# Far-edge packing redistributed over Vector, Scalar and GpSimd, with new batch sizes, a new key encoding and target copies moved to Vector

A Trainium2 kernel in raw Bass, reviewed for correctness before it was run.

## The reference

~~~python
import numpy as np
import jax
import jax.numpy as jnp
def _softmax(x, axis=-1):
    return jax.nn.softmax(x, axis=axis)
def _gelu(x):
    return jax.nn.gelu(x, approximate=True)
def _silu(x):
    return jax.nn.silu(x)
def _sigmoid(x):
    return jax.nn.sigmoid(x)
def _layernorm(x, axis=-1, eps=1e-05):
    m = jnp.mean(x, axis=axis, keepdims=True)
    v = jnp.var(x, axis=axis, keepdims=True)
    return (x - m) / jnp.sqrt(v + eps)
def _scatter_add(tgt, idx, src, axis=0):
    return tgt.at[idx].add(src)
def _segment_sum(src, seg, n):
    return jax.ops.segment_sum(src, seg, n)
kernel_name = 'mk_gnn_preln_d1_gnn_r64_d26a28'
def setup_inputs(seed: int=0):
    np.random.seed(seed)
    _w = jnp.asarray
    def _rec_inputs():
        import jax
        import jax.numpy as jnp
        _gk = jax.random.key(seed)
        x = -0.0001006 + 1 * jax.random.normal(jax.random.fold_in(_gk, 1), (100000, 96), jnp.float32)
        _s = jax.random.randint(jax.random.fold_in(_gk, 2), (25000,), 0, 100000, jnp.int32)
        _d = jax.random.randint(jax.random.fold_in(_gk, 3), (25000,), 0, 100000, jnp.int32)
        _loop = jnp.arange(100000, dtype=jnp.int32)
        src = jnp.concatenate([_s, _d, _loop])
        dst = jnp.concatenate([_d, _s, _loop])
        _o = jnp.argsort(dst, stable=True)
        src = src[_o]
        dst = dst[_o]
        return (x, src, dst)
    x, src, dst = _rec_inputs()
    def _L0_gnn_setup():
        import jax, jax.numpy as jnp
        import numpy as np
        N_NODES = 50000
        N_EDGES = 12500
        D_IN = 96
        D_OUT = 96
        key = jax.random.key(seed)
        k1, k2, k3, k4 = jax.random.split(key, 4)
        x = jax.random.normal(k1, (N_NODES, D_IN), dtype=jnp.float32)
        edge_index = jax.random.randint(k2, (2, N_EDGES), 0, N_NODES, dtype=jnp.int64)
        W = jax.random.normal(k3, (D_IN, D_OUT), dtype=jnp.float32) * (1.0 / np.sqrt(D_IN))
        b = jax.random.normal(k4, (D_OUT,), dtype=jnp.float32) * 0.01
        return {'x': x, 'edge_index': edge_index, 'W': W, 'b': b}
    _L0_gnn_all = _L0_gnn_setup()
    _L0_gnn_in = {k: v for k, v in _L0_gnn_all.items() if k in ('W', 'b')}
    del _L0_gnn_all
    return {'x': x, 'src': src, 'dst': dst, 'L0_gnn_W': _L0_gnn_in['W'], 'L0_gnn_b': _L0_gnn_in['b']}
def reference(x, src, dst, L0_gnn_W, L0_gnn_b):
    import jax
    import jax.numpy as jnp
    def _L0_gnn_ref(x, edge_index, W, b):
        import jax, jax.numpy as jnp
        import numpy as np
        N_NODES = 50000
        N_EDGES = 12500
        D_IN = 96
        D_OUT = 96
        num_nodes = x.shape[0]
        src, dst = (edge_index[0], edge_index[1])
        messages = x[src] @ W + b
        out = jax.ops.segment_sum(messages, dst, num_segments=num_nodes)
        deg = jax.ops.segment_sum(jnp.ones((dst.shape[0],), dtype=x.dtype), dst, num_segments=num_nodes)
        deg = jnp.clip(deg, 1.0, None)
        return out / deg[:, None]
    edge_index = jnp.stack([src, dst])
    h = jnp.maximum(_layernorm(x, axis=-1), 0.0)
    x = x + _L0_gnn_ref(h, edge_index, L0_gnn_W, L0_gnn_b)
    return x
_drawn_inputs = setup_inputs
def setup_inputs(seed=0):
    import zlib
    import numpy as np
    out = dict(_drawn_inputs(seed))
    spreads = {}
    factors = {'L0_gnn_b': 7.199}
    for name, (base, spread) in spreads.items():
        noise = np.random.default_rng([zlib.crc32(name.encode()), seed]).standard_normal(out[name].shape)
        drawn = base * np.exp(spread * noise) if base else spread * noise
        out[name] = jnp.asarray(drawn.astype(out[name].dtype))
    for name, factor in factors.items():
        out[name] = (out[name] * factor).astype(out[name].dtype)
    return out
~~~

## The kernel before

This version passed the check below.

Parts that the change does not touch are left out, as marked.

~~~python
from contextlib import ExitStack
import concourse.bass as bass
from concourse import mybir
ALU = mybir.AluOpType
ACT = mybir.ActivationFunctionType
AX = mybir.AxisListType
F32 = mybir.dt.float32
I32 = mybir.dt.int32
P = 128
EPS = 1e-5
KEEP = mybir.dt.float32
SEG_ROWS = 125
SEGS = 12
SEG = 100
CAP = 56
ROUNDS = CAP // 8
BATCH = 4
SPREAD = 3
SRC_BITS = 17
TILES = 3
WINDOW = TILES * P
SLOTS = 2
GROUP = 4
SKIP = 56
DVE_COPY = 1
RING = 3
TABLE_ROWS = 88
EDGE_ROWS = 120
NODE_ROWS = 125
def gnn_layer(nc, x, src, dst, W, b, out):
    N, D = x.shape
    E = src.shape[0]
    A = D + 1
    FAR = E - N
    assert SEG_ROWS * SEGS * SEG == E and N < 1 << SRC_BITS and SEG << SRC_BITS < 1 << 24
    STEP = GROUP * WINDOW
    STEPS = -(-N // STEP)
    BACK = STEPS * STEP - N
    WINDOWS = STEPS * GROUP
    BLOCKS = WINDOWS // TABLE_ROWS
    BLOCK_STEPS = TABLE_ROWS // GROUP
    assert BLOCKS * TABLE_ROWS == WINDOWS and STEPS % RING == 0
    PACKED = SLOTS * P
    LIST_ROWS = 126 * 400
    assert LIST_ROWS >= FAR + PACKED + 1
    GT = GROUP * TILES
    GS = GROUP * SLOTS
    LN = GT + GS
    LATE = P - SKIP
    EDGE_TILES = E // EDGE_ROWS
    NODE_TILES = N // NODE_ROWS
    assert EDGE_TILES * EDGE_ROWS == E and NODE_TILES * NODE_ROWS == N
    with ExitStack() as ctx:
        def sb(name, shape, dt=F32):
            return ctx.enter_context(nc.sbuf_tensor(name, shape, dt))
        def sem(name):
            return ctx.enter_context(nc.semaphore(name))
        ps = ctx.enter_context(nc.psum_tensor("ps", [P, 8, 512], F32))
# ... lines 59 to 107 left out
        def early_sb(name, shape, dt=F32):
            return early.enter_context(nc.sbuf_tensor(name, shape, dt))
        packed = [nc.dram_tensor(f"packed{i}", [LIST_ROWS, 2], F32).ap() for i in range(SPREAD)]
# ... lines 111 to 114 left out
        far = early_sb("far", [SEG_ROWS, SEGS * SEG])
        ahead = early_sb("ahead", [SEG_ROWS, SEGS * SEG], I32)
        rev_pos = early_sb("rev_pos", [SEG_ROWS, SEG])
        found = early_sb("found", [SEG_ROWS, SEGS, CAP])
        found_i = early_sb("found_i", [SEG_ROWS, SEGS, CAP], I32)
        part_i = early_sb("part_i", [SEG_ROWS, 2, SEGS, CAP], I32)
        valid = early_sb("valid", [SEG_ROWS, SEGS, CAP])
        slot_no = early_sb("slot_no", [SEG_ROWS, CAP])
        tgt = early_sb("tgt", [SEG_ROWS, SEGS, CAP])
        pairs = early_sb("pairs", [SEG_ROWS, SEGS, CAP, 2])
        heads = early_sb("heads", [SEG_ROWS, SEGS + 3])
        head_no = early_sb("head_no", [SEG_ROWS, SEGS + 3])
        rank = early_sb("rank", [SEG_ROWS, SEGS + 3])
# ... lines 128 to 149 left out
        next_set = sem("next_set")
        next_loaded = sem("next_loaded")
        cleared = [sem(f"cleared{i}") for i in range(SPREAD)]
        rank_ready = sem("rank_ready")
        tests_ready = sem("tests_ready")
        tests_summed = sem("tests_summed")
        pairs_ready = sem("pairs_ready")
        scattered = sem("scattered")
        heads_ready = sem("heads_ready")
        ahead_ready = sem("ahead_ready")
        far_found = sem("far_found")
        counted = sem("counted")
        summed = sem("summed")
# ... lines 163 to 176 left out
        acc_dram = nc.dram_tensor("acc_dram", [N + P, A], F32).ap()
# ... lines 178 to 233 left out
        def _(sp):
# ... lines 235 to 282 left out
            with sp.If(edges_broken(sp) != 0):
# ... lines 284 to 290 left out
                with sp.Fori(0, NODE_TILES) as i:
                    sp.dma_start(n_acc[:, :], acc_dram[bass.ds(i * NODE_ROWS, NODE_ROWS), :]).then_inc(n_in, 16)
                    sp.dma_start(n_x[:, :], x[bass.ds(i * NODE_ROWS, NODE_ROWS), :]).then_inc(n_in, 16)
                    sp.wait_ge(n_done, i + 1)
                    sp.dma_start(out[bass.ds(i * NODE_ROWS, NODE_ROWS), :], n_out[:, :]).then_inc(n_stored, 16)
                    sp.wait_ge(n_stored, i * 16 + 16)
                    sp.sem_inc(sp_gate, 1)
# ... lines 298 to 300 left out
        def _(pool):
            C = 0
            def link(ins):
                nonlocal C
                C += 1
                ins.then_inc(p_chain, 1)
            link(pool.memset(ident[:, :], 0.0))
            link(pool.iota(head_no[:, :], [[SEG, SEGS + 3]], base=0, channel_multiplier=SEGS * SEG,
                           allow_small_or_imprecise_dtypes=True))
            link(pool.iota(rev_pos[:, :], [[-1, SEG]], base=SEG - 1, channel_multiplier=0,
                           allow_small_or_imprecise_dtypes=True))
            link(pool.iota(base[:, :], [[TABLE_ROWS, BLOCKS]], base=0, channel_multiplier=1,
                           allow_small_or_imprecise_dtypes=True))
            pool.wait_ge(p_chain, C)
            pool.affine_select(out=ident[:, :], in_=ident[:, :], compare_op=ALU.not_equal, fill=1.0,
                               base=0, pattern=[[-1, P]], channel_multiplier=1).then_inc(c_pool, 1)
            pool.tensor_scalar(rev_pos[:, :], rev_pos[:, :], float(1 << SRC_BITS), 1.0, ALU.mult,
                               ALU.add).then_inc(c_pool, 1)
            link(pool.tensor_scalar(late[:, :], base[:, :], float(WINDOWS - GROUP), float(-BACK), ALU.is_ge, ALU.mult))
            pool.wait_ge(p_chain, C)
            link(pool.tensor_scalar(base[:, :], base[:, :], float(WINDOW), None, ALU.mult))
            pool.wait_ge(p_chain, C)
            link(pool.tensor_tensor(base[:, :], base[:, :], late[:, :], ALU.add))
            pool.wait_ge(p_chain, C)
            pool.tensor_scalar(base_less[:, :], base[:, :], -0.5, None, ALU.add).then_inc(c_pool, 1)
            pool.wait_ge(dst_loaded, 16)
            pool.tensor_tensor(ahead[:, 0:SEGS * SEG - 1], e_dst[:, 0:SEGS * SEG - 1], e_dst[:, 1:SEGS * SEG],
                               ALU.subtract).then_inc(ahead_ready, 1)
            pool.wait_ge(next_loaded, 16)
            pool.tensor_tensor(ahead[:, SEGS * SEG - 1:], e_dst[:, SEGS * SEG - 1:], e_next[:, 0:1],
                               ALU.subtract).then_inc(ahead_ready, 1)
            pool.iota(own_rows[:, :], [[CAP, SEGS // SPREAD], [0, SPREAD]], base=0,
                      channel_multiplier=LIST_ROWS // 126, allow_small_or_imprecise_dtypes=True).then_inc(c_pool, 1)
            pool.iota(slot_no[:, :], [[1, CAP]], base=0, channel_multiplier=0,
                      allow_small_or_imprecise_dtypes=True).then_inc(c_pool, 1)
            pool.iota(node_no[:, :, :], [[1, TILES], [TILES, P]], base=0, channel_multiplier=0,
                      allow_small_or_imprecise_dtypes=True).then_inc(c_pool, 1)
            pool.iota(node_late[:, :], [[1, LATE * TILES]], base=TILES * SKIP, channel_multiplier=0,
                      allow_small_or_imprecise_dtypes=True).then_inc(c_pool, 1)
            link(pool.memset(later[:, :], 1.0))
            pool.wait_ge(p_chain, C)
            pool.affine_select(out=later[:, :], in_=later[:, :], compare_op=ALU.is_gt, fill=0.0,
                               base=0, pattern=[[1, P]], channel_multiplier=-1).then_inc(c_pool, 1)
            pool.iota(dump_row[:, :], [[0, 1]], base=N, channel_multiplier=1,
                      allow_small_or_imprecise_dtypes=True).then_inc(c_pool, 1)
            pool.wait_ge(chunk_ready, 1)
            for g in range(BLOCKS):
                pool.indirect_dma_start(out=chunk_dst[:, g, :], out_offset=None,
                                        in_=dst.rearrange("(c e) -> c e", e=SEG),
                                        in_offset=bass.IndirectOffsetOnAxis(ap=chunk_i[:, g:g + 1], axis=0)
                                        ).then_inc(chunk_loaded, 16)
            pool.wait_ge(rank_ready, 1)
            for i in range(SPREAD):
                pool.wait_ge(cleared[i], 16)
            for j in range(SEGS):
                if j % BATCH == 0:
                    pool.wait_ge(pairs_ready, 2 * (j // BATCH + 1))
                pool.indirect_dma_start(out=packed[j % SPREAD],
                                        out_offset=bass.IndirectOffsetOnAxis(ap=rank_i[:, j:j + 1], axis=0),
                                        in_=pairs[:, j].rearrange("p c k -> p (c k)"),
                                        in_offset=None).then_inc(scattered, 16)
            pool.wait_ge(scattered, 16 * SEGS)
            pool.wait_ge(start_ready, 1)
            for g in range(BLOCKS):
                for i in range(SPREAD):
                    pool.indirect_dma_start(out=wpairs[:, g, i, :], out_offset=None, in_=packed[i],
                                            in_offset=bass.IndirectOffsetOnAxis(ap=start_i[:, g:g + 1], axis=0)
                                            ).then_inc(wpairs_loaded[g], 16)
            def indices(s, r):
                pool.tensor_copy(far_i[:, r, :], src_table[:, bass.ds(s, 1), :].rearrange("p o t -> p (o t)")
                                 ).then_inc(idx_ready, 1)
            pool.wait_ge(table_ready, 1)
            indices(0, 0)
            def body(it, first, last):
                for r in range(RING):
                    s = it * RING + r
# ... lines 377 to 379 left out
                    if first and r == 1:
                        pool.wait_ge(table_ready, BLOCKS)
                    indices(s + 1, (r + 1) % RING)
                    if not first:
# ... lines 384 to 392 left out
            with pool.If(edges_broken(pool) != 0):
                pool.wait_ge(g_cleared, 16 * 101)
                with pool.Fori(0, EDGE_TILES) as i:
# ... lines 396 to 405 left out
                    pool.indirect_dma_start(out=acc_dram,
                                            out_offset=bass.IndirectOffsetOnAxis(ap=gi_put[:, 0:1], axis=0),
                                            in_=g_new[:, :], in_offset=None).then_inc(g_put, 16)
                    pool.wait_ge(g_put, i * 16 + 16)
                    pool.sem_inc(pool_gate, 1)
# ... lines 411 to 413 left out
        def _(dve):
            C = 0
# ... lines 416 to 421 left out
            dve.memset(e_next[:, 0:1], float(N)).then_inc(next_set, 1)
            dve.memset(e_next[:, 1:3], float(-10 * N)).then_inc(next_set, 1)
            dve.memset(zeros[:, :], 0.0).then_inc(c_dve, 1)
            link(dve.memset(Waug[:, D:A], 0.0))
# ... lines 426 to 432 left out
            link(dve.memset(tgt_table[:, STEPS:, :], 0.0))
            def own_statistics(it, r):
                rows = x_in[:, r].rearrange("p w (t d) -> p d (w t)", d=D)
                for k in range(0, GT, 2):
# ... lines 437 to 443 left out
            link(dve.tensor_copy(heads[:, SEGS:], e_next[:, :]))
            dve.tensor_copy(heads[:, 0:SEGS], dst_seg[:, :, 0]).then_inc(heads_ready, 1)
            dve.wait_ge(heads_ready, 1)
            dve.wait_ge(c_pool, 2)
            settle()
            link(dve.tensor_tensor(rank[:, :], head_no[:, :], heads[:, :], ALU.subtract))
# ... lines 450 to 456 left out
            dve.scalar_tensor_tensor(out=far[:, :], in0=ahead[:, :], scalar=0.0, in1=far[:, :], op0=ALU.is_equal,
                                     op1=ALU.max).then_inc(far_found, 1)
            link(dve.tensor_tensor(gap[:, 0], rank[:, 1:SEGS + 1], rank[:, 0:SEGS], ALU.subtract))
            link(dve.tensor_tensor(gap[:, 1], rank[:, SPREAD:SEGS + SPREAD], rank[:, 0:SEGS], ALU.subtract))
# ... lines 461 to 463 left out
            settle()
            link(dve.tensor_scalar(gap[:, 0], gap[:, 0], float(CAP), None, ALU.is_gt))
            link(dve.tensor_scalar(gap[:, 1], gap[:, 1], float(CAP), None, ALU.is_lt))
            dve.wait_ge(c_dve, 6)
            settle()
            dve.tensor_reduce(faults[0:SEG_ROWS, 1:3], gap[:, :, :], AX.X, ALU.add).then_inc(tests_ready, 1)
            def pack(j0):
                replaced = {}
                for k in range(ROUNDS):
                    taken = {}
                    for j in range(j0, j0 + BATCH):
                        if k > 0:
                            dve.wait_ge(d_chain, replaced[j])
                        link(dve.max(found[:, j, 8 * k:8 * k + 8], key[:, j, :]))
                        taken[j] = C
                    if k < ROUNDS - 1:
                        for j in range(j0, j0 + BATCH):
                            dve.wait_ge(d_chain, taken[j])
                            link(dve.match_replace(out=key[:, j, :], in_to_replace=found[:, j, 8 * k:8 * k + 8],
                                                   in_values=key[:, j, :], imm_value=0.0))
                            replaced[j] = C
            def unpack(j0):
                J = slice(j0, j0 + BATCH)
                settle()
                link(dve.tensor_scalar(found_i[:, J], found[:, J], -1.0, None, ALU.add))
                link(dve.tensor_tensor(tgt[:, J],
                                       heads[:, J].rearrange("p (s o) -> p s o", o=1).to_broadcast([SEG_ROWS, BATCH, CAP]),
                                       slot_no.rearrange("p (o c) -> p o c", o=1).to_broadcast([SEG_ROWS, BATCH, CAP]),
                                       ALU.subtract))
                link(dve.tensor_scalar(valid[:, J], found[:, J], 0.5, None, ALU.is_gt))
                settle()
                link(dve.tensor_scalar(part_i[:, 0, J], found_i[:, J], (1 << SRC_BITS) - 1, None, ALU.bitwise_and))
                link(dve.tensor_scalar(part_i[:, 1, J], found_i[:, J], SRC_BITS, None, ALU.arith_shift_right))
                settle()
                dve.tensor_tensor(pairs[:, J, :, 0], part_i[:, 0, J], valid[:, J], ALU.mult).then_inc(pairs_ready, 1)
                link(dve.scalar_tensor_tensor(out=tgt[:, J], in0=tgt[:, J], scalar=float(SEG - 1), in1=part_i[:, 1, J],
                                              op0=ALU.add, op1=ALU.subtract))
                settle()
                dve.tensor_tensor(pairs[:, J, :, 1], tgt[:, J], valid[:, J], ALU.mult).then_inc(pairs_ready, 1)
            pack(0)
            dve.wait_ge(counted, BLOCKS)
            link(dve.tensor_scalar(chunk[:, :], sign_sum[:, :], 0.5, SEG_ROWS * SEGS / 2.0 - 1.0, ALU.mult, ALU.add))
            dve.wait_ge(tests_summed, 1)
            dve.wait_ge(c_pool, 5)
            link(dve.tensor_reduce(fine[:, 0:1], ps[0:SEG_ROWS, 3, 0:3], AX.X, ALU.add))
            link(dve.tensor_scalar(fine[:, 1:2], ps[0:SEG_ROWS, 3, 9:10], float(FAR), None, ALU.is_equal))
            link(dve.tensor_tensor(rank[:, 0:SEGS], rank[:, 0:SEGS], own_rows[:, :], ALU.subtract))
            settle()
            dve.tensor_scalar(chunk_i[:, :], chunk[:, :], 0.0, None, ALU.max).then_inc(chunk_ready, 1)
            link(dve.tensor_scalar(chunk[:, :], chunk[:, :], 0.0, None, ALU.max))
            link(dve.scalar_tensor_tensor(out=fine[:, 2:3], in0=fine[:, 0:1], scalar=0.0, in1=fine[:, 1:2],
                                          op0=ALU.is_equal, op1=ALU.mult))
            settle()
            dve.scalar_tensor_tensor(out=rank_i[:, :], in0=rank[:, 0:SEGS], scalar=fine[:, 2:3], in1=own_rows[:, :],
                                     op0=ALU.mult, op1=ALU.add).then_inc(rank_ready, 1)
            unpack(0)
            for j in range(BATCH, SEGS, BATCH):
                pack(j)
                unpack(j)
            dve.wait_ge(chunk_loaded, 16 * BLOCKS)
            for g in range(BLOCKS):
                link(dve.tensor_scalar(below_c[:, g, :], chunk_dst[:, g, :], base[:, g:g + 1], None, ALU.is_lt))
            settle()
            link(dve.tensor_reduce(start[:, :], below_c[:, :, :], AX.X, ALU.add))
            settle()
            link(dve.scalar_tensor_tensor(out=start[:, :], in0=chunk[:, :], scalar=float(SEG), in1=start[:, :],
                                          op0=ALU.mult, op1=ALU.add))
            settle()
            link(dve.tensor_tensor(start[:, :], start[:, :], base[:, :], ALU.subtract))
            settle()
            link(dve.tensor_scalar(start[:, :], start[:, :], 0.0, float(FAR), ALU.max, ALU.min))
            settle()
            dve.tensor_copy(start_i[:, :], start[:, :]).then_inc(start_ready, 1)
            own_statistics(0, 0)
            for g in range(BLOCKS):
                dve.wait_ge(wpairs_loaded[g], 16 * SPREAD)
                link(dve.tensor_tensor(wpairs[:, g, 0], wpairs[:, g, 0], wpairs[:, g, 1], ALU.add))
                settle()
                link(dve.tensor_tensor(wpairs[:, g, 0], wpairs[:, g, 0], wpairs[:, g, 2], ALU.add))
                settle()
                got = wpairs[:, g, 0].rearrange("p (c k) -> p k c", k=2)
                link(dve.tensor_scalar(wedge[:, g, 0, :], got[:, 0, :], 0.0, float(N - 1), ALU.max, ALU.min))
                link(dve.tensor_scalar(wedge[:, g, 1, :], got[:, 1, :], base[:, g:g + 1], None, ALU.subtract))
                link(dve.tensor_scalar(wtest[:, g, 0:1], start[:, g:g + 1], float(FAR - PACKED), None, ALU.is_lt))
                link(dve.tensor_scalar(wtest[:, g, 1:2], start[:, g:g + 1], float(FAR - P), None, ALU.is_lt))
                settle()
                link(dve.scalar_tensor_tensor(out=faults[0:TABLE_ROWS, 3 + 2 * g:4 + 2 * g],
                                              in0=wedge[:, g, 1, PACKED:PACKED + 1], scalar=float(WINDOW),
                                              in1=wtest[:, g, 0:1], op0=ALU.is_lt, op1=ALU.mult))
                link(dve.scalar_tensor_tensor(out=faults[0:TABLE_ROWS, 4 + 2 * g:5 + 2 * g],
                                              in0=wedge[:, g, 1, P:P + 1], scalar=float(TILES * SKIP),
                                              in1=wtest[:, g, 1:2], op0=ALU.is_lt, op1=ALU.mult))
                dve.sem_inc(wedge_ready, 1)
                dve.wait_ge(turned, 2 * SLOTS * (g + 1))
                for kind, table in enumerate((src_table, tgt_table)):
                    for t in range(SLOTS):
                        link(dve.tensor_copy(
                            table[:, g * BLOCK_STEPS:(g + 1) * BLOCK_STEPS, :]
                            .rearrange("p s (w t) -> p s w t", t=SLOTS)[:, :, :, t],
# ... lines 563 to 574 left out
            settle()
            dve.tensor_scalar(flag_i[:, :], flag[0:1, 3:4], 1.0, None, ALU.min).then_inc(flag_ready, 1)
            dve.wait_ge(c_pool, 7)
            def far_statistics(it, r):
                dve.wait_ge(gathered[r], it * (16 * GS) + 16 * GS)
                rows = x_far[:, r].rearrange("p k d -> p d k")
                for k in range(0, GS, 2):
                    last = dve.bn_stats(stats[:, r, GT + k:GT + k + 2, :].rearrange("p k c -> p (k c)"),
                                        rows[:, :, k:k + 2])
                return last
            def hits(it, r, w):
                s = it * RING + r
                if w == 0:
                    if not (isinstance(s, int) and s < RING):
                        dve.wait_ge(z_ready, (s - RING + 1) * GROUP)
                    dve.wait_ge(far_ready, s + 1)
                early_hits(r, w)
                late_hits(r, w)
# ... lines 593 to 595 left out
            def late_hits(r, w):
                dve.tensor_scalar(hit1[:, r, w], node_late[:, :], far_n[:, r, SLOTS * w + 1:SLOTS * w + 2],
                                  None, ALU.is_equal).then_inc(hits_ready, 1)
            def inverse(it, r):
                dve.wait_ge(std_ready, it * RING + r + 1)
                dve.reciprocal(ln[:, r, 1], ln[:, r, 0]).then_inc(ln_chain, 1)
            def shift(it, r):
                dve.wait_ge(stats_ready, it * RING + r + 1)
                dve.wait_ge(ln_chain, it * RING + r + 1)
                dve.scalar_tensor_tensor(out=ln[:, r, 2], in0=stats[:, r, :, 1], scalar=-1.0, in1=ln[:, r, 1],
                                         op0=ALU.mult, op1=ALU.mult).then_inc(ln_ready, 1)
            def copy_zT(it, r, first):
                s = it * RING + r
                dve.wait_ge(z_ready, s * GROUP + DVE_COPY + 1)
                if not first:
                    dve.wait_ge(m_ready, (s - 1) * GROUP + DVE_COPY + 1)
                dve.tensor_copy(zT[:, DVE_COPY, :], ps[0:A, DVE_COPY, 0:WINDOW]).then_inc(zT_copied, 1)
            def half_of(it, r, half):
                s = it * RING + r
                w0 = half * (GROUP // 2)
                M = ps[:, 4 + w0:4 + w0 + GROUP // 2, 0:TILES * A].rearrange("p w (t a) -> p w t a", t=TILES)
# ... lines 617 to 621 left out
            def divide(it, r, half):
                s, w0, M = half_of(it, r, half)
                dve.wait_ge(f_chain, s * 2 + half + 1)
                dve.tensor_tensor(scaled[:, half], M[:, :, :, 0:D],
                                  recip[:, half].rearrange("p w (t o) -> p w t o", o=1)
                                  .to_broadcast([P, GROUP // 2, TILES, D]), ALU.mult).then_inc(f_read, 1)
            def add_x(it, r, half):
                s, w0, M = half_of(it, r, half)
                if half == 0 and not (isinstance(s, int) and s < RING):
                    dve.wait_ge(stored[r], it * 32)
                dve.wait_ge(f_read, s * 2 + half + 1)
                dve.tensor_tensor(y[:, r, w0:w0 + GROUP // 2],
                                  scaled[:, half].rearrange("p w t d -> p w (t d)"),
                                  x_in[:, r, w0:w0 + GROUP // 2], ALU.add).then_inc(y_ready, 1)
            far_statistics(0, 0).then_inc(stats_ready, 1)
            for w in range(GROUP - 1):
                hits(0, 0, w)
            early_hits(0, GROUP - 1)
            late_hits(0, GROUP - 1)
            inverse(0, 0)
            shift(0, 0)
            def body(it, first, last):
                for r in range(RING):
                    before = (it, r - 1) if r > 0 else (it - 1, RING - 1)
                    after = (it, r + 1) if r < RING - 1 else (it + 1, 0)
                    old = r > 0 or not first
                    new = r < RING - 1 or not last
                    if new:
                        far_statistics(*after)
                        own_statistics(*after).then_inc(stats_ready, 1)
                    if old:
                        degrees(*before, 1)
                    if new:
                        hits(*after, 0)
                    if old:
                        divide(*before, 1)
# ... lines 658 to 678 left out
            with dve.If(edges_broken(dve) != 0):
                dve.memset(g_h[:, D:A], 1.0).then_inc(g_ones, 1)
                dve.wait_ge(g_loaded, 32)
                with dve.Fori(0, EDGE_TILES) as i:
                    c = i * 9
                    dve.tensor_copy(gi_src[:, :], src_all[:, bass.ds(i, 1)]).then_inc(g_chain, 1)
                    dve.tensor_copy(gi_dst[:, :], dst_all[:, bass.ds(i, 1)]).then_inc(g_chain, 1)
                    dve.tensor_copy(g_dst[:, :], dst_all[:, bass.ds(i, 1)]).then_inc(g_chain, 1)
                    dve.wait_ge(g_chain, c + 3)
                    dve.tensor_copy(g_dstb[:, :], g_dst[:, 0:1].to_broadcast([EDGE_ROWS, EDGE_ROWS])).then_inc(g_idx, 1)
                    dve.wait_ge(g_dstT, i + 1)
                    dve.tensor_scalar(g_eq[:, :], ps[0:EDGE_ROWS, 0, 0:EDGE_ROWS], g_dst[:, 0:1], None,
# ... lines 691 to 695 left out
                    dve.wait_ge(g_chain, c + 4)
                    dve.tensor_scalar(g_small[:, 9:10], g_small[:, 8:9], 1.0, None, ALU.min).then_inc(g_chain, 1)
                    dve.tensor_tensor(g_small[:, 10:11], dump_row[0:EDGE_ROWS, :], g_dst[:, 0:1],
                                      ALU.subtract).then_inc(g_chain, 1)
                    dve.wait_ge(g_chain, c + 6)
                    dve.scalar_tensor_tensor(out=gi_put[:, :], in0=g_small[:, 10:11], scalar=g_small[:, 9:10],
                                             in1=g_dst[:, :], op0=ALU.mult, op1=ALU.add).then_inc(g_chain, 1)
                    dve.wait_ge(g_gx, i * 16 + 16)
                    dve.bn_stats(g_small[:, 0:6], g_x[:, :]).then_inc(g_chain, 1)
# ... lines 705 to 707 left out
                    dve.wait_ge(g_chain, c + 9)
                    dve.tensor_scalar(g_small[:, 13:14], g_small[:, 12:13], EPS, None, ALU.add).then_inc(g_var, 1)
                    dve.wait_ge(g_std, i + 1)
                    dve.reciprocal(g_small[:, 15:16], g_small[:, 14:15]).then_inc(g_scale, 1)
                    dve.wait_ge(g_scale, i * 2 + 1)
                    dve.scalar_tensor_tensor(out=g_small[:, 8:9], in0=g_small[:, 11:12], scalar=-1.0,
                                             in1=g_small[:, 15:16], op0=ALU.mult, op1=ALU.mult).then_inc(g_scale, 1)
                    dve.wait_ge(g_sum, i + 1)
                    dve.wait_ge(g_gacc, i * 16 + 16)
                    dve.tensor_tensor(g_new[:, :], ps[0:EDGE_ROWS, 1, 0:A], g_acc[:, :], ALU.add).then_inc(g_news, 1)
                    dve.wait_ge(g_put, i * 16 + 16)
                    dve.sem_inc(dve_gate, 1)
                with dve.Fori(0, NODE_TILES) as i:
                    dve.wait_ge(n_T, i + 1)
                    dve.tensor_copy(n_zT[:, :], ps[0:A, 2, 0:NODE_ROWS]).then_inc(n_zTs, 1)
                    dve.wait_ge(n_mm, i + 1)
                    dve.tensor_scalar(n_deg[:, 0:1], ps[0:NODE_ROWS, 3, D:A], 1.0, None, ALU.max).then_inc(n_chain, 1)
                    dve.wait_ge(n_chain, i * 2 + 1)
                    dve.reciprocal(n_deg[:, 1:2], n_deg[:, 0:1]).then_inc(n_chain, 1)
                    dve.wait_ge(n_chain, i * 2 + 2)
                    dve.scalar_tensor_tensor(out=n_out[:, :], in0=ps[0:NODE_ROWS, 3, 0:D], scalar=n_deg[:, 1:2],
                                             in1=n_x[:, :], op0=ALU.mult, op1=ALU.add).then_inc(n_done, 1)
        @block.scalar
        def _(act):
            act.wait_ge(c_dve, 1)
            for i in range(SPREAD):
                act.dma_start(packed[i].rearrange("(p r) k -> p (r k)", p=126),
                              zeros[0:126, :]).then_inc(cleared[i], 16)
            act.wait_ge(heads_spread, SEGS)
            act.wait_ge(c_pool, 3)
            for g in range(BLOCKS):
                act.activation(signs[:, g].rearrange("p (k n) -> p k n", k=SPREAD),
                               ps[0:TABLE_ROWS, 0:SPREAD, 0:SEG_ROWS * BATCH], ACT.Sign,
                               bias=base_less[:, g:g + 1], scale=-1.0,
                               accum_out=sign_sum[:, g:g + 1]).then_inc(counted, 1)
            act.wait_ge(c_dve, 6)
            act.wait_ge(ahead_ready, 2)
            act.activation(spare[:, 0], ahead[:, :], ACT.Relu, accum_out=faults[0:SEG_ROWS, 0:1]).then_inc(summed, 1)
            act.wait_ge(far_found, 1)
            act.activation(spare[:, 1], far[:, :], ACT.Copy, accum_out=faults[0:SEG_ROWS, 9:10]).then_inc(summed, 1)
            def targets(s, r):
                act.activation(far_n[:, r, :], tgt_table[:, bass.ds(s, 1), :].rearrange("p o t -> p (o t)"),
                               ACT.Copy).then_inc(far_ready, 1)
            act.wait_ge(table_ready, 1)
            targets(0, 0)
            targets(1, 1)
            def copy_zT(s, w, first):
                if w == DVE_COPY:
                    return
                act.wait_ge(z_ready, s * GROUP + w + 1)
                if not first:
                    act.wait_ge(m_ready, (s - 1) * GROUP + w + 1)
                act.activation(zT[:, w, :], ps[0:A, w, 0:WINDOW], ACT.Copy).then_inc(zT_ready, 1)
            def deviation(s, r):
                act.wait_ge(stats_ready, s + 1)
                act.activation(ln[:, r, 0], stats[:, r, :, 2], ACT.Sqrt, bias=eps[:, :], scale=1.0 / D).then_inc(std_ready, 1)
            deviation(0, 0)
            def body(it, first, last):
                for r in range(RING):
                    s = it * RING + r
                    L = ln[:, r]
                    if not first:
                        act.wait_ge(z_ready, (s - RING + 1) * GROUP)
                    act.wait_ge(ln_ready, s + 1)
                    for w in range(GROUP):
                        for t in range(SLOTS):
# ... lines 774 to 781 left out
                                                  bias=L[:, 2, k:k + 1], scale=L[:, 1, k:k + 1])
                        done.then_inc(h_ready, 1)
                        if w > 0:
                            copy_zT(s, w - 1, first and r == 0)
                        elif r > 0 or not first:
                            copy_zT(s - 1, GROUP - 1, first and r == 1)
                        if w == 0 and not (last and r > 0):
                            if first and r == 0:
                                act.wait_ge(table_ready, BLOCKS)
                            targets(s + 2, (r + 2) % RING)
            iterations(act, body)
            copy_zT(STEPS - 1, GROUP - 1, False)
            with act.If(edges_broken(act) != 0):
                with act.Fori(0, EDGE_TILES) as i:
                    act.wait_ge(g_var, i + 1)
                    act.activation(g_small[:, 14:15], g_small[:, 13:14], ACT.Sqrt).then_inc(g_std, 1)
                    act.wait_ge(g_scale, i * 2 + 2)
                    act.activation(g_h[:, 0:D], g_x[:, :], ACT.Relu, bias=g_small[:, 8:9],
                                   scale=g_small[:, 15:16]).then_inc(g_hs, 1)
        @block.tensor
        def _(pe):
            pe.wait_ge(c_dve, 6)
            pe.wait_ge(c_pool, 1)
            pe.wait_ge(heads_ready, 1)
            for j in range(SEGS):
                pe.matmul(ps[0:TABLE_ROWS, j // BATCH, (j % BATCH) * SEG_ROWS:(j % BATCH + 1) * SEG_ROWS],
                          heads[:, j:j + 1].to_broadcast([SEG_ROWS, TABLE_ROWS]), ident[0:SEG_ROWS, 0:SEG_ROWS],
                          start=True, stop=True).then_inc(heads_spread, 1)
            pe.wait_ge(tests_ready, 1)
            pe.wait_ge(summed, 2)
            pe.matmul(ps[0:SEG_ROWS, 3, 0:10], ones[0:SEG_ROWS, 0:SEG_ROWS], faults[0:SEG_ROWS, :],
                      start=True, stop=True).then_inc(tests_summed, 1)
            pe.wait_ge(w_loaded, 32)
            pe.wait_ge(c_pool, 9)
            for g in range(BLOCKS):
                pe.wait_ge(wedge_ready, g + 1)
                if g > 0:
                    pe.wait_ge(table_ready, g)
                for kind in range(2):
                    for t in range(SLOTS):
                        pe.transpose(ps[:, 4 + kind * SLOTS + t, 0:TABLE_ROWS], wedge[:, g, kind, t * P:(t + 1) * P],
                                     ident[0:TABLE_ROWS, 0:TABLE_ROWS]).then_inc(turned, 1)
            pe.wait_ge(faults_ready, 1)
            pe.matmul(ps[0:1, 0, 0:2], ones[:, 0:1], flag[:, 0:2], start=True, stop=True).then_inc(faults_summed, 1)
            pe.wait_ge(flag_ready, 1)
            def zT_taken(s, w):
# ... lines 828 to 844 left out
            def product(s, w, first):
# ... lines 846 to 848 left out
                for t in range(TILES):
                    last = pe.matmul(ps[:, 4 + w, t * A:(t + 1) * A], zT[:, w, t * P:(t + 1) * P], Waug[:, :],
                                     start=True, stop=True)
                last.then_inc(m_ready, 1)
            def body(it, first, last):
                for r in range(RING):
                    s = it * RING + r
# ... lines 856 to 878 left out
_INS = ["x", "src", "dst", "L0_gnn_W", "L0_gnn_b"]
def kernel(**inputs):
# ... lines 881 to 886 left out
    for name in _INS:
        a = _np.ascontiguousarray(inputs[name])
        arrays[f"in_{name}_dram"] = a
        args.append(nc.dram_tensor(f"in_{name}_dram", a.shape, _mybir.dt.from_np(a.dtype), kind="ExternalInput").ap())
    args.append(nc.dram_tensor("out_0_dram", inputs["x"].shape, _mybir.dt.float32, kind="ExternalOutput").ap())
# ... lines 892 to 895 left out
~~~

## The change

The setup phase picks the far edges of each segment with repeated max and match-replace on Vector. This version takes work off Vector: Scalar converts the split key fields, and GpSimd computes target nodes for the first two batches and the chunk index. The key now carries `SEG - i` in its upper bits, so an empty slot decodes to zeros without a separate mask on the source. In the main loop the small copy into `far_n` moves from Scalar to Vector, and own-row statistics run ahead of the gathered rows.

~~~diff
--- before.py
+++ after.py
@@ -13,9 +13,10 @@
 SEGS = 12
 SEG = 100
 CAP = 56
 ROUNDS = CAP // 8
-BATCH = 4
+BATCHES = ((0, 6), (6, 9), (9, 12))
+BANK_SEGS = 4
 SPREAD = 3
 SRC_BITS = 17
 TILES = 3
 WINDOW = TILES * P
@@ -31,9 +32,9 @@
     N, D = x.shape
     E = src.shape[0]
     A = D + 1
     FAR = E - N
-    assert SEG_ROWS * SEGS * SEG == E and N < 1 << SRC_BITS and SEG << SRC_BITS < 1 << 24
+    assert SEG_ROWS * SEGS * SEG == E and N < 1 << SRC_BITS and (SEG + 1) << SRC_BITS <= 1 << 24
     STEP = GROUP * WINDOW
     STEPS = -(-N // STEP)
     BACK = STEPS * STEP - N
     WINDOWS = STEPS * GROUP
@@ -117,8 +118,9 @@
         rev_pos = early_sb("rev_pos", [SEG_ROWS, SEG])
         found = early_sb("found", [SEG_ROWS, SEGS, CAP])
         found_i = early_sb("found_i", [SEG_ROWS, SEGS, CAP], I32)
         part_i = early_sb("part_i", [SEG_ROWS, 2, SEGS, CAP], I32)
+        place = early_sb("place", [SEG_ROWS, SEGS, CAP])
         valid = early_sb("valid", [SEG_ROWS, SEGS, CAP])
         slot_no = early_sb("slot_no", [SEG_ROWS, CAP])
         tgt = early_sb("tgt", [SEG_ROWS, SEGS, CAP])
         pairs = early_sb("pairs", [SEG_ROWS, SEGS, CAP, 2])
@@ -152,8 +154,11 @@
         cleared = [sem(f"cleared{i}") for i in range(SPREAD)]
         rank_ready = sem("rank_ready")
         tests_ready = sem("tests_ready")
         tests_summed = sem("tests_summed")
+        picked = sem("picked")
+        placed = sem("placed")
+        tgt_ready = sem("tgt_ready")
         pairs_ready = sem("pairs_ready")
         scattered = sem("scattered")
         heads_ready = sem("heads_ready")
         ahead_ready = sem("ahead_ready")
@@ -306,17 +311,16 @@
                 ins.then_inc(p_chain, 1)
             link(pool.memset(ident[:, :], 0.0))
             link(pool.iota(head_no[:, :], [[SEG, SEGS + 3]], base=0, channel_multiplier=SEGS * SEG,
                            allow_small_or_imprecise_dtypes=True))
-            link(pool.iota(rev_pos[:, :], [[-1, SEG]], base=SEG - 1, channel_multiplier=0,
+            link(pool.iota(rev_pos[:, :], [[-1, SEG]], base=SEG, channel_multiplier=0,
                            allow_small_or_imprecise_dtypes=True))
             link(pool.iota(base[:, :], [[TABLE_ROWS, BLOCKS]], base=0, channel_multiplier=1,
                            allow_small_or_imprecise_dtypes=True))
             pool.wait_ge(p_chain, C)
             pool.affine_select(out=ident[:, :], in_=ident[:, :], compare_op=ALU.not_equal, fill=1.0,
                                base=0, pattern=[[-1, P]], channel_multiplier=1).then_inc(c_pool, 1)
-            pool.tensor_scalar(rev_pos[:, :], rev_pos[:, :], float(1 << SRC_BITS), 1.0, ALU.mult,
-                               ALU.add).then_inc(c_pool, 1)
+            pool.tensor_scalar(rev_pos[:, :], rev_pos[:, :], float(1 << SRC_BITS), None, ALU.mult).then_inc(c_pool, 1)
             link(pool.tensor_scalar(late[:, :], base[:, :], float(WINDOWS - GROUP), float(-BACK), ALU.is_ge, ALU.mult))
             pool.wait_ge(p_chain, C)
             link(pool.tensor_scalar(base[:, :], base[:, :], float(WINDOW), None, ALU.mult))
             pool.wait_ge(p_chain, C)
@@ -330,9 +334,9 @@
             pool.tensor_tensor(ahead[:, SEGS * SEG - 1:], e_dst[:, SEGS * SEG - 1:], e_next[:, 0:1],
                                ALU.subtract).then_inc(ahead_ready, 1)
             pool.iota(own_rows[:, :], [[CAP, SEGS // SPREAD], [0, SPREAD]], base=0,
                       channel_multiplier=LIST_ROWS // 126, allow_small_or_imprecise_dtypes=True).then_inc(c_pool, 1)
-            pool.iota(slot_no[:, :], [[1, CAP]], base=0, channel_multiplier=0,
+            pool.iota(slot_no[:, :], [[1, CAP]], base=-SEG, channel_multiplier=0,
                       allow_small_or_imprecise_dtypes=True).then_inc(c_pool, 1)
             pool.iota(node_no[:, :, :], [[1, TILES], [TILES, P]], base=0, channel_multiplier=0,
                       allow_small_or_imprecise_dtypes=True).then_inc(c_pool, 1)
             pool.iota(node_late[:, :], [[1, LATE * TILES]], base=TILES * SKIP, channel_multiplier=0,
@@ -342,8 +346,20 @@
             pool.affine_select(out=later[:, :], in_=later[:, :], compare_op=ALU.is_gt, fill=0.0,
                                base=0, pattern=[[1, P]], channel_multiplier=-1).then_inc(c_pool, 1)
             pool.iota(dump_row[:, :], [[0, 1]], base=N, channel_multiplier=1,
                       allow_small_or_imprecise_dtypes=True).then_inc(c_pool, 1)
+            pool.wait_ge(heads_ready, 1)
+            pool.wait_ge(c_pool, 5)
+            link(pool.tensor_tensor(tgt[:, :, :],
+                                    heads[:, 0:SEGS].rearrange("p (s o) -> p s o", o=1).to_broadcast([SEG_ROWS, SEGS, CAP]),
+                                    slot_no.rearrange("p (o c) -> p o c", o=1).to_broadcast([SEG_ROWS, SEGS, CAP]),
+                                    ALU.subtract))
+            pool.wait_ge(p_chain, C)
+            pool.sem_inc(tgt_ready, 1)
+            pool.wait_ge(counted, BLOCKS)
+            link(pool.tensor_scalar(chunk[:, :], sign_sum[:, :], 0.5, SEG_ROWS * SEGS / 2.0 - 1.0, ALU.mult, ALU.add))
+            pool.wait_ge(p_chain, C)
+            pool.tensor_scalar(chunk_i[:, :], chunk[:, :], 0.0, None, ALU.max).then_inc(chunk_ready, 1)
             pool.wait_ge(chunk_ready, 1)
             for g in range(BLOCKS):
                 pool.indirect_dma_start(out=chunk_dst[:, g, :], out_offset=None,
                                         in_=dst.rearrange("(c e) -> c e", e=SEG),
@@ -351,15 +367,23 @@
                                         ).then_inc(chunk_loaded, 16)
             pool.wait_ge(rank_ready, 1)
             for i in range(SPREAD):
                 pool.wait_ge(cleared[i], 16)
-            for j in range(SEGS):
-                if j % BATCH == 0:
-                    pool.wait_ge(pairs_ready, 2 * (j // BATCH + 1))
-                pool.indirect_dma_start(out=packed[j % SPREAD],
-                                        out_offset=bass.IndirectOffsetOnAxis(ap=rank_i[:, j:j + 1], axis=0),
-                                        in_=pairs[:, j].rearrange("p c k -> p (c k)"),
-                                        in_offset=None).then_inc(scattered, 16)
+            for k, (j0, j1) in enumerate(BATCHES):
+                if k < len(BATCHES) - 1:
+                    pool.wait_ge(placed, 2 * (k + 1))
+                    link(pool.tensor_scalar(valid[:, j0:j1], place[:, j0:j1], 0.5, None, ALU.is_gt))
+                    link(pool.tensor_tensor(tgt[:, j0:j1], tgt[:, j0:j1], place[:, j0:j1], ALU.subtract))
+                    pool.wait_ge(p_chain, C)
+                    link(pool.tensor_tensor(pairs[:, j0:j1, :, 1], tgt[:, j0:j1], valid[:, j0:j1], ALU.mult))
+                    pool.wait_ge(p_chain, C)
+                else:
+                    pool.wait_ge(pairs_ready, 1)
+                for j in range(j0, j1):
+                    pool.indirect_dma_start(out=packed[j % SPREAD],
+                                            out_offset=bass.IndirectOffsetOnAxis(ap=rank_i[:, j:j + 1], axis=0),
+                                            in_=pairs[:, j].rearrange("p c k -> p (c k)"),
+                                            in_offset=None).then_inc(scattered, 16)
             pool.wait_ge(scattered, 16 * SEGS)
             pool.wait_ge(start_ready, 1)
             for g in range(BLOCKS):
                 for i in range(SPREAD):
@@ -466,68 +490,64 @@
             link(dve.tensor_scalar(gap[:, 1], gap[:, 1], float(CAP), None, ALU.is_lt))
             dve.wait_ge(c_dve, 6)
             settle()
             dve.tensor_reduce(faults[0:SEG_ROWS, 1:3], gap[:, :, :], AX.X, ALU.add).then_inc(tests_ready, 1)
-            def pack(j0):
+            def pick(j0, j1):
                 replaced = {}
                 for k in range(ROUNDS):
                     taken = {}
-                    for j in range(j0, j0 + BATCH):
+                    for j in range(j0, j1):
                         if k > 0:
                             dve.wait_ge(d_chain, replaced[j])
                         link(dve.max(found[:, j, 8 * k:8 * k + 8], key[:, j, :]))
                         taken[j] = C
                     if k < ROUNDS - 1:
-                        for j in range(j0, j0 + BATCH):
+                        for j in range(j0, j1):
                             dve.wait_ge(d_chain, taken[j])
                             link(dve.match_replace(out=key[:, j, :], in_to_replace=found[:, j, 8 * k:8 * k + 8],
                                                    in_values=key[:, j, :], imm_value=0.0))
                             replaced[j] = C
-            def unpack(j0):
-                J = slice(j0, j0 + BATCH)
+            def split(j0, j1):
                 settle()
-                link(dve.tensor_scalar(found_i[:, J], found[:, J], -1.0, None, ALU.add))
-                link(dve.tensor_tensor(tgt[:, J],
-                                       heads[:, J].rearrange("p (s o) -> p s o", o=1).to_broadcast([SEG_ROWS, BATCH, CAP]),
-                                       slot_no.rearrange("p (o c) -> p o c", o=1).to_broadcast([SEG_ROWS, BATCH, CAP]),
-                                       ALU.subtract))
-                link(dve.tensor_scalar(valid[:, J], found[:, J], 0.5, None, ALU.is_gt))
+                link(dve.tensor_copy(found_i[:, j0:j1], found[:, j0:j1]))
                 settle()
-                link(dve.tensor_scalar(part_i[:, 0, J], found_i[:, J], (1 << SRC_BITS) - 1, None, ALU.bitwise_and))
-                link(dve.tensor_scalar(part_i[:, 1, J], found_i[:, J], SRC_BITS, None, ALU.arith_shift_right))
+                link(dve.tensor_scalar(part_i[:, 0, j0:j1], found_i[:, j0:j1], (1 << SRC_BITS) - 1, None,
+                                       ALU.bitwise_and))
+                link(dve.tensor_scalar(part_i[:, 1, j0:j1], found_i[:, j0:j1], SRC_BITS, None,
+                                       ALU.arith_shift_right))
                 settle()
-                dve.tensor_tensor(pairs[:, J, :, 0], part_i[:, 0, J], valid[:, J], ALU.mult).then_inc(pairs_ready, 1)
-                link(dve.scalar_tensor_tensor(out=tgt[:, J], in0=tgt[:, J], scalar=float(SEG - 1), in1=part_i[:, 1, J],
-                                              op0=ALU.add, op1=ALU.subtract))
-                settle()
-                dve.tensor_tensor(pairs[:, J, :, 1], tgt[:, J], valid[:, J], ALU.mult).then_inc(pairs_ready, 1)
-            pack(0)
-            dve.wait_ge(counted, BLOCKS)
-            link(dve.tensor_scalar(chunk[:, :], sign_sum[:, :], 0.5, SEG_ROWS * SEGS / 2.0 - 1.0, ALU.mult, ALU.add))
+                dve.sem_inc(picked, 1)
+            pick(*BATCHES[0])
+            split(*BATCHES[0])
             dve.wait_ge(tests_summed, 1)
             dve.wait_ge(c_pool, 5)
             link(dve.tensor_reduce(fine[:, 0:1], ps[0:SEG_ROWS, 3, 0:3], AX.X, ALU.add))
             link(dve.tensor_scalar(fine[:, 1:2], ps[0:SEG_ROWS, 3, 9:10], float(FAR), None, ALU.is_equal))
             link(dve.tensor_tensor(rank[:, 0:SEGS], rank[:, 0:SEGS], own_rows[:, :], ALU.subtract))
             settle()
-            dve.tensor_scalar(chunk_i[:, :], chunk[:, :], 0.0, None, ALU.max).then_inc(chunk_ready, 1)
-            link(dve.tensor_scalar(chunk[:, :], chunk[:, :], 0.0, None, ALU.max))
             link(dve.scalar_tensor_tensor(out=fine[:, 2:3], in0=fine[:, 0:1], scalar=0.0, in1=fine[:, 1:2],
                                           op0=ALU.is_equal, op1=ALU.mult))
             settle()
             dve.scalar_tensor_tensor(out=rank_i[:, :], in0=rank[:, 0:SEGS], scalar=fine[:, 2:3], in1=own_rows[:, :],
                                      op0=ALU.mult, op1=ALU.add).then_inc(rank_ready, 1)
-            unpack(0)
-            for j in range(BATCH, SEGS, BATCH):
-                pack(j)
-                unpack(j)
+            for k in range(1, len(BATCHES)):
+                pick(*BATCHES[k])
+                split(*BATCHES[k])
+            J = slice(*BATCHES[-1])
+            dve.wait_ge(tgt_ready, 1)
+            link(dve.tensor_scalar(valid[:, J], part_i[:, 1, J], 0.5, None, ALU.is_gt))
+            link(dve.tensor_tensor(tgt[:, J], tgt[:, J], part_i[:, 1, J], ALU.subtract))
+            settle()
+            dve.wait_ge(placed, 2 * len(BATCHES))
+            dve.tensor_tensor(pairs[:, J, :, 1], tgt[:, J], valid[:, J], ALU.mult).then_inc(pairs_ready, 1)
+            dve.wait_ge(chunk_ready, 1)
             dve.wait_ge(chunk_loaded, 16 * BLOCKS)
             for g in range(BLOCKS):
                 link(dve.tensor_scalar(below_c[:, g, :], chunk_dst[:, g, :], base[:, g:g + 1], None, ALU.is_lt))
             settle()
             link(dve.tensor_reduce(start[:, :], below_c[:, :, :], AX.X, ALU.add))
             settle()
-            link(dve.scalar_tensor_tensor(out=start[:, :], in0=chunk[:, :], scalar=float(SEG), in1=start[:, :],
+            link(dve.scalar_tensor_tensor(out=start[:, :], in0=chunk_i[:, :], scalar=float(SEG), in1=start[:, :],
                                           op0=ALU.mult, op1=ALU.add))
             settle()
             link(dve.tensor_tensor(start[:, :], start[:, :], base[:, :], ALU.subtract))
             settle()
@@ -543,8 +563,10 @@
                 settle()
                 got = wpairs[:, g, 0].rearrange("p (c k) -> p k c", k=2)
                 link(dve.tensor_scalar(wedge[:, g, 0, :], got[:, 0, :], 0.0, float(N - 1), ALU.max, ALU.min))
                 link(dve.tensor_scalar(wedge[:, g, 1, :], got[:, 1, :], base[:, g:g + 1], None, ALU.subtract))
+                settle()
+                dve.sem_inc(wedge_ready, 1)
                 link(dve.tensor_scalar(wtest[:, g, 0:1], start[:, g:g + 1], float(FAR - PACKED), None, ALU.is_lt))
                 link(dve.tensor_scalar(wtest[:, g, 1:2], start[:, g:g + 1], float(FAR - P), None, ALU.is_lt))
                 settle()
                 link(dve.scalar_tensor_tensor(out=faults[0:TABLE_ROWS, 3 + 2 * g:4 + 2 * g],
@@ -552,9 +574,8 @@
                                               in1=wtest[:, g, 0:1], op0=ALU.is_lt, op1=ALU.mult))
                 link(dve.scalar_tensor_tensor(out=faults[0:TABLE_ROWS, 4 + 2 * g:5 + 2 * g],
                                               in0=wedge[:, g, 1, P:P + 1], scalar=float(TILES * SKIP),
                                               in1=wtest[:, g, 1:2], op0=ALU.is_lt, op1=ALU.mult))
-                dve.sem_inc(wedge_ready, 1)
                 dve.wait_ge(turned, 2 * SLOTS * (g + 1))
                 for kind, table in enumerate((src_table, tgt_table)):
                     for t in range(SLOTS):
                         link(dve.tensor_copy(
@@ -581,8 +602,11 @@
                 for k in range(0, GS, 2):
                     last = dve.bn_stats(stats[:, r, GT + k:GT + k + 2, :].rearrange("p k c -> p (k c)"),
                                         rows[:, :, k:k + 2])
                 return last
+            def targets(it, r):
+                dve.tensor_copy(far_n[:, r, :], tgt_table[:, bass.ds(it * RING + r, 1), :].rearrange("p o t -> p (o t)")
+                                ).then_inc(far_ready, 1)
             def hits(it, r, w):
                 s = it * RING + r
                 if w == 0:
                     if not (isinstance(s, int) and s < RING):
@@ -632,8 +656,10 @@
                 dve.wait_ge(f_read, s * 2 + half + 1)
                 dve.tensor_tensor(y[:, r, w0:w0 + GROUP // 2],
                                   scaled[:, half].rearrange("p w t d -> p w (t d)"),
                                   x_in[:, r, w0:w0 + GROUP // 2], ALU.add).then_inc(y_ready, 1)
+            dve.wait_ge(table_ready, BLOCKS)
+            targets(0, 0)
             far_statistics(0, 0).then_inc(stats_ready, 1)
             for w in range(GROUP - 1):
                 hits(0, 0, w)
             early_hits(0, GROUP - 1)
@@ -646,10 +672,11 @@
                     after = (it, r + 1) if r < RING - 1 else (it + 1, 0)
                     old = r > 0 or not first
                     new = r < RING - 1 or not last
                     if new:
-                        far_statistics(*after)
-                        own_statistics(*after).then_inc(stats_ready, 1)
+                        targets(*after)
+                        own_statistics(*after)
+                        far_statistics(*after).then_inc(stats_ready, 1)
                     if old:
                         degrees(*before, 1)
                     if new:
                         hits(*after, 0)
@@ -736,22 +763,20 @@
             act.wait_ge(heads_spread, SEGS)
             act.wait_ge(c_pool, 3)
             for g in range(BLOCKS):
                 act.activation(signs[:, g].rearrange("p (k n) -> p k n", k=SPREAD),
-                               ps[0:TABLE_ROWS, 0:SPREAD, 0:SEG_ROWS * BATCH], ACT.Sign,
+                               ps[0:TABLE_ROWS, 0:SPREAD, 0:SEG_ROWS * BANK_SEGS], ACT.Sign,
                                bias=base_less[:, g:g + 1], scale=-1.0,
                                accum_out=sign_sum[:, g:g + 1]).then_inc(counted, 1)
             act.wait_ge(c_dve, 6)
             act.wait_ge(ahead_ready, 2)
             act.activation(spare[:, 0], ahead[:, :], ACT.Relu, accum_out=faults[0:SEG_ROWS, 0:1]).then_inc(summed, 1)
             act.wait_ge(far_found, 1)
             act.activation(spare[:, 1], far[:, :], ACT.Copy, accum_out=faults[0:SEG_ROWS, 9:10]).then_inc(summed, 1)
-            def targets(s, r):
-                act.activation(far_n[:, r, :], tgt_table[:, bass.ds(s, 1), :].rearrange("p o t -> p (o t)"),
-                               ACT.Copy).then_inc(far_ready, 1)
-            act.wait_ge(table_ready, 1)
-            targets(0, 0)
-            targets(1, 1)
+            for k, (j0, j1) in enumerate(BATCHES):
+                act.wait_ge(picked, k + 1)
+                act.activation(pairs[:, j0:j1, :, 0], part_i[:, 0, j0:j1], ACT.Copy).then_inc(placed, 1)
+                act.activation(place[:, j0:j1], part_i[:, 1, j0:j1], ACT.Copy).then_inc(placed, 1)
             def copy_zT(s, w, first):
                 if w == DVE_COPY:
                     return
                 act.wait_ge(z_ready, s * GROUP + w + 1)
@@ -784,12 +809,8 @@
                         if w > 0:
                             copy_zT(s, w - 1, first and r == 0)
                         elif r > 0 or not first:
                             copy_zT(s - 1, GROUP - 1, first and r == 1)
-                        if w == 0 and not (last and r > 0):
-                            if first and r == 0:
-                                act.wait_ge(table_ready, BLOCKS)
-                            targets(s + 2, (r + 2) % RING)
             iterations(act, body)
             copy_zT(STEPS - 1, GROUP - 1, False)
             with act.If(edges_broken(act) != 0):
                 with act.Fori(0, EDGE_TILES) as i:
@@ -803,9 +824,10 @@
             pe.wait_ge(c_dve, 6)
             pe.wait_ge(c_pool, 1)
             pe.wait_ge(heads_ready, 1)
             for j in range(SEGS):
-                pe.matmul(ps[0:TABLE_ROWS, j // BATCH, (j % BATCH) * SEG_ROWS:(j % BATCH + 1) * SEG_ROWS],
+                pe.matmul(ps[0:TABLE_ROWS, j // BANK_SEGS,
+                             (j % BANK_SEGS) * SEG_ROWS:(j % BANK_SEGS + 1) * SEG_ROWS],
                           heads[:, j:j + 1].to_broadcast([SEG_ROWS, TABLE_ROWS]), ident[0:SEG_ROWS, 0:SEG_ROWS],
                           start=True, stop=True).then_inc(heads_spread, 1)
             pe.wait_ge(tests_ready, 1)
             pe.wait_ge(summed, 2)
~~~

## The check

The check is the build for the chip, then a run in the instruction-level simulator with its race detector on. The run must end, and the outputs must be finite and agree with the reference within bounds. The ways it can end:

A. it passes
B. a data race: two accesses to the same memory (SBUF, PSUM or DRAM) that nothing orders, a PSUM bank conflict among them
C. a semaphore race: a wait that different increments can meet, or an increment or clear that is not ordered with a wait and can change what the wait sees
D. deadlock or hang: instructions wait on each other for ever, whether the build finds the cycle, the simulator stops, or the run times out
E. NaN or inf turns up in an output or on the way
F. wrong values: finite, but they differ from the reference by more than the check allows
G. a read of memory that was never written or still holds another tile's data, or an access out of bounds
H. the build refuses the kernel: no space, an operand or instruction that the hardware rules do not allow, or a check of the builder such as low-precision accumulation
I. the chip stops the program with an error

## The review, before the run

**Key encoding.** `rev_pos` is now `(SEG - i) << 17`, so the largest key is 100·131072 + 99999 = 13,207,199. That is below 2^24 and therefore exact in fp32. An empty slot has `found` = 0, so both parts are 0 and the dropped source mask is not needed. The last position still gives a place of 1, so `> 0.5` separates it from empty. With `slot_no` based at `-SEG`, the target is heads − slot + 100 − (100 − i) = heads − slot + i, as before. The lines that build `key` are not shown. The old `valid` test already required 0 for unselected edges.

**`part_i`, `place`, `pairs`.**
- `split` ends with `settle()` and `dve.sem_inc(picked, 1)`, and Scalar waits `picked, k + 1`.
- Scalar is the only engine that increments `placed`, in order and twice per batch. GpSimd waits for 2 and 4, Vector for 6.
- GpSimd writes `pairs[..., 1]` only after Scalar's `[..., 0]` of that batch, and waits on `p_chain` before the scatter.
- For segments 9–11 Vector waits `placed, 2 * len(BATCHES)` before its write and `pairs_ready`. GpSimd's single `pairs_ready` wait therefore covers Scalar's half transitively.

**`tgt`, `valid`.** GpSimd fills all of `tgt` after `heads_ready` and `c_pool, 5`; `slot_no` is the fifth `c_pool` increment. `tgt_ready` follows a `p_chain` wait. Later writers are disjoint: GpSimd takes 0–8 and Vector takes 9–11.

**`chunk_i`.** GpSimd waits `counted, BLOCKS` (3) and settles `chunk` before writing `chunk_i`. Both the gather and Vector wait `chunk_ready`. The value is an exact integer, clamped at 0, so the int32 conversion is safe. Vector no longer waits `counted` itself, but `chunk_ready` still orders Scalar's reads of banks 0–2 before the later flag matmul into bank 0.

**Deadlock.**
- Vector increments `picked` before it waits for `tests_summed`.
- That sum needs `summed, 2`, which Scalar reaches before its first `picked` wait.
- GpSimd's waits on `counted`, `rank_ready` and `placed` depend on nothing later in its own stream.
- Vector's `tgt_ready` and `chunk_ready` come earlier in GpSimd's stream than the scatters.
- No cycle was found.

**`wedge_ready`.** It now fires after an added `settle()` following both `wedge` writes. The `faults` writes that follow touch nothing the transposes read, and `faults_ready` still comes later.

**`far_n` on Vector.**
- `targets(0,0)` follows `table_ready, BLOCKS`, then one call per `after`, so step s is increment s+1. `hits` waits exactly `far_ready, s + 1`.
- The slot being overwritten was last read by step s−2 on the same engine. The previous body's `z_ready` wait in `copy_zT` also puts those reads behind it.
- The largest index is 65, since the last body skips `after`.
- Scalar loses its `table_ready` waits, but `ln_ready` orders its normalisation after Vector's setup.

**Statistics order.** `stats_ready` now sits on the last far `bn_stats`. Vector's in-order stream means the own rows are done too, the same reliance as before in the other order. Neither wait depends on the other.

**PSUM.** `BANK_SEGS` = 4 keeps the heads at 500 columns in banks 0–2. Nothing else moves.

**Builder rules.** `place` adds 2,688 bytes per partition and there are three more semaphores. The full SBUF total is not visible. Mixed int32/fp32 operands on Vector and an int32 input on Scalar were already used. No GpSimd operand is in PSUM.

**Least trusted place.** The handover of `pairs` among three engines deserves the least trust, because its interleaved columns share the same address range. The `placed` waits order every such pair. After that come the SBUF headroom and the unseen lines that build `key`.

Chances: A 0.82, B 0.05, C 0.02, D 0.02, E 0.01, F 0.04, G 0.01, H 0.03, I 0.00.
Forecast: A

## The result

The version passed the check.

## Which parts matter

Each of these was run through the same check:

- the change without its part at lines 310 to 346 (from `link(pool.iota(rev_pos[:, :], [[-1, SEG]], base=SEG - 1, channel_multi`) of the kernel before: deadlocked ("DeadlockException: Deadlock detected! / simulate(): machine quiescent with 27 timeline(s) still parked — deadlock: /   core 0 I-1140: parked on SemWait { wait: SyncWait { sync_type: semaphore, id: 143, ant_name: Some("tgt_ready"), wait_mode: sem_ge_imm, wait_value: Some(1), wait_reg: None }, receive_overhead_ns: 7 }")

## Why

The version passed the build and the simulator with its race detector on, so these orderings held in that run. One run with a part left out bears on one of them. The slips below were not run unless stated.

**`tgt_ready` and `chunk_ready`.** The order on GpSimd is `pool.sem_inc(tgt_ready, 1)`, then the `chunk_i` write with `.then_inc(chunk_ready, 1)`, then the gathers, then the scatters. Vector reaches `dve.wait_ge(tgt_ready, 1)` after its third `split`, and only then increments `pairs_ready`. GpSimd waits for `pairs_ready` in its last scatter batch.

- With the part at lines 310 to 346 left out, no line increments `tgt_ready`, and the run stopped with a wait on `tgt_ready` for 1. That is a wait with no producer, not a cycle.
- By the code, GpSimd would also stand at `pool.wait_ge(chunk_ready, 1)`, because Vector's old `chunk_i` write is gone. The printed message does not show that wait.
- A `tgt_ready` increment placed after the scatter loop would make a true cycle. GpSimd would wait for `pairs_ready` and Vector for `tgt_ready`.

**`placed` and the halves of `pairs`.** Scalar alone increments `placed`, twice per batch and in order. GpSimd's `pool.wait_ge(placed, 2 * (k + 1))` gives 2 and 4, and Vector waits for 6. Each engine therefore writes column 1 of a batch only after Scalar has written column 0. The single `pairs_ready` increment carries both halves of segments 9 to 11 to GpSimd. Without Vector's wait for 6, the last scatter could read a source column that Scalar had not yet written.

**`tgt` and `valid`.** GpSimd fills all twelve segments of `tgt`. It later updates 0 to 8, and Vector updates 9 to 11. `pool.wait_ge(c_pool, 5)` covers `slot_no`, the fifth `c_pool` increment.

**Key encoding.** The largest key is 100·131072 + 99999 = 13,207,199, below 2^24, which the new assert guards. The target is heads − (slot − 100) − (100 − i) = heads − slot + i, as before. Position 99 yields place 1, and an empty slot yields 0. With `base=-SEG` omitted from `slot_no`, every far target would be 100 too low.

**`wedge_ready`.** The increment moved ahead of the fault tests, with its own `settle()` before `dve.sem_inc(wedge_ready, 1)`. The Trainium skill, "PSUM — Partial Sum Buffer", says that an increment on a sequencer-only instruction can fire while earlier engine work is in flight. Without that `settle()`, TensorE could transpose a half-written `wedge`.

**`far_n`.** Each `targets` call adds one to `far_ready`, and `hits` waits for s + 1. The write for step s + 1 reuses the slot of step s − 2. Both run on Vector. The calls of Vector's `copy_zT`, whose `z_ready` wait the review places between them, are in lines left out.

**Not settled.** The run with a part left out hung before any output, so it tests neither the new encoding nor the `c_pool, 5` wait. The lines that build `key`, the body of `settle()`, and whether later tensors share bytes with those from `early_sb` are left out. For those, only the passing run speaks.

## On a chip

Source numbers up to 99,999 and the place fields now pass through Scalar `ACT.Copy` from int32 to fp32, and GpSimd writes `chunk_i`, by its name and use int32 (its declaration is left out), from fp32. Nothing shown measures whether those conversions are exact on a chip. That the values fit in fp32 rests on the code.

## The review in hindsight

The forecast was right. The deciding step was listing each engine's waits in stream order, above all "Vector's `tgt_ready` and `chunk_ready` come earlier in GpSimd's stream than the scatters." The run with that part left out parked on `tgt_ready`, so the version needs that producer; the run does not test its place in the stream. The count of `placed` as 2, 4 and 6, and the transitive cover by the single `pairs_ready`, closed the handover it trusted least.

Two gaps remain. The builder paragraph says mixed dtypes were "already used" on Vector and Scalar, but does not take up GpSimd's write of `chunk_i`, whose int32 conversion the review treats only as a question of value; the build accepted it. The review also did not ask whether `place` and the other `early_sb` tensors might share bytes with later ones, now that GpSimd and Scalar access more of them; the name of that allocator invited the question.

## What to carry to other kernels

When work moves from one engine to another, check that every semaphore still waited for, old or new, has a producer. That producer must come before any wait in its own stream that depends on what the waiter does after its wait. The run with the producing part left out ended in a wait that nothing could meet. When a bare `sem_inc` is moved earlier, check that a completion wait for the data or an explicit drain comes before it, since the Trainium skill, "PSUM — Partial Sum Buffer", says a sequencer instruction such as a nop does not signal that engine work has finished.
